# A change to a kernel

A Trainium2 kernel in Tile for eight cores. Each change is traced through the code before it is run; then its result is given, and at the end why.

## The inputs

From the reference program:

~~~python
kernel_name = 'mk_adj_preln_d2_adj_256_6af9d3'
~~~

The reference program's inputs, by name, type and shape, before any split over the cores:

~~~text
x: bfloat16 [128, 128, 256]
adj: bfloat16 [128, 128, 128]
L0_gnn_weight: bfloat16 [256, 256]
L0_gnn_bias: bfloat16 [256]
L1_gnn_fc_w: bfloat16 [256, 2048]
L1_gnn_fc_b: bfloat16 [2048]
L1_gnn_q_w: bfloat16 [256, 1]
L1_gnn_q_b: bfloat16 [1]
L1_gnn_k_w: bfloat16 [256, 1]
L1_gnn_k_b: bfloat16 [1]
L1_gnn_fp_w: bfloat16 [2048, 256]
L1_gnn_fp_b: bfloat16 [256]
~~~

## The kernel

This version passes the check below. Lines that stand in the diff are not repeated here, as marked.

~~~python
import numpy as np
import concourse.bass as bass
import concourse.tile as tile
from concourse import mybir
from concourse.masks import make_identity
ACT = mybir.ActivationFunctionType
OP = mybir.AluOpType
AX = mybir.AxisListType
F32 = mybir.dt.float32
BF = mybir.dt.bfloat16
P = 128
NG = 16
GS = 4
H = 8
D = 256
SHIFT = 39.6
ALL8 = ("core_a", "core_b", "hbm")
def input_shard_spec():
    return {
        "x": (ALL8, None, None),
        "adj": (ALL8, None, None),
        "L1_gnn_fc_w": (None, ALL8),
        "L1_gnn_fc_b": (ALL8,),
        "L1_gnn_fp_w": (ALL8, None),
    }
def kernel(tc, ins, outs):
# ... lines 27 to 33 stand in the diff
        tc.tile_pool(name="io", bufs=1) as io,
# ... lines 35 to 311 stand in the diff
~~~

## The check

Each version is built for the chip and then run in the instruction-level simulator with its race detector on. The run must end, and the outputs must be finite and agree with the reference within bounds. A version can fail by a data race, a semaphore race, a deadlock, NaN or inf, wrong values, a read of memory that it has not written, or a refusal by the build. The simulator fills memory that was never written with NaN and refuses most reads of bytes that still belong to an earlier tile. Tile gives a tile its slot at its first write; tiles of one tag take their slots in the order in which the code first writes them, while other ready work may be reordered; a deadlock over slots is found when the kernel is built. The race detector takes semaphore waits and drains, with what follows from them, as order. Queue order serves between TensorE's matmuls and transposes, except in the row-tile case below; on another engine it does not order a compute instruction's write after an earlier compute instruction's read, whatever the distance. It also counts as data races, when nothing orders them, two engines on one PSUM bank and 32-partition quadrant, reads included; two matmuls from different row tiles of one tiling mode into one bank and quadrant; and two Pool instructions in which different Q7 cores both read or both write the same 16 partitions, the cores being counted from each operand's start partition. A wait on an engine's compute instruction covers its earlier compute instructions. Most reads of SBUF or PSUM bytes last written under another tensor's name are refused, padding included.

## Change 1, to the kernel above

~~~diff
--- before.py
+++ after.py
@@ -27,7 +27,8 @@
     nc = tc.nc
     x, adj, out = ins["x"], ins["adj"], outs[0]
     groups = [list(range(8))]
-    MC = D + 2
+    MQ = D + 2
+    MC = D + 4
     PS = bass.MemoryType.PSUM
     with (
         tc.tile_pool(name="const", bufs=1) as cp,
@@ -35,277 +36,422 @@
         tc.tile_pool(name="work", bufs=2) as wk,
         tc.tile_pool(name="dram", bufs=2, space=bass.MemoryType.DRAM) as dp,
         tc.tile_pool(name="ps", bufs=1, space=PS) as ps,
+        tc.manual_schedule(),
     ):
+        NW = NG // GS
+        xv = x.rearrange("g n d -> n g d")
+        av = adj.rearrange("g n m -> n g m")
+        ov = out.rearrange("(r g) n d -> n r g d", r=8)
+        xs = [io.tile([P, GS, D], BF, name=f"x{G}") for G in range(NW)]
+        ads = [io.tile([P, GS, P], BF, name=f"a{G}") for G in range(NW)]
+        fcw = cp.tile([P, 2, D], BF, name="fcw")
+        fpx = cp.tile([P, 2, MQ], BF, name="fpx")
+        fcb = cp.tile([P, 2], BF, name="fcb")
+        w0 = cp.tile([P, 2, D], BF, name="w0")
+        b0 = cp.tile([P, D], BF, name="b0")
+        fpbc = cp.tile([P, 2], BF, name="fpbc")
+        qkb = cp.tile([P, 2], BF, name="qkb")
+        nc.sync.dma_start(out=fcw[:], in_=ins["L1_gnn_fc_w"].rearrange("(c p) d -> p c d", p=P))
+        nc.scalar.dma_start(out=fpx[:, :, D:D + 1], in_=ins["L1_gnn_q_w"].rearrange("(c p) d -> p c d", p=P))
+        nc.sync.dma_start(out=fpx[:, :, 0:D], in_=ins["L1_gnn_fp_w"].rearrange("(c p) d -> p c d", p=P))
+        nc.scalar.dma_start(out=fpx[:, :, D + 1:D + 2], in_=ins["L1_gnn_k_w"].rearrange("(c p) d -> p c d", p=P))
+        nc.sync.dma_start(out=xs[0][:], in_=xv[:, 0:GS, :])
+        nc.scalar.dma_start(out=fcb[:], in_=ins["L1_gnn_fc_b"].rearrange("(c p) -> p c", p=P))
+        nc.sync.dma_start(out=ads[0][:], in_=av[:, 0:GS, :])
+        nc.sync.dma_start(out=w0[:], in_=ins["L0_gnn_weight"].rearrange("(c p) d -> p c d", p=P))
+        nc.sync.dma_start(out=b0[:], in_=ins["L0_gnn_bias"][:].unsqueeze(0).to_broadcast([P, D]))
+        nc.sync.dma_start(out=xs[1][:], in_=xv[:, GS:2 * GS, :])
+        nc.sync.dma_start(out=ads[1][:], in_=av[:, GS:2 * GS, :])
+        nc.sync.dma_start(out=fpbc[:], in_=ins["L1_gnn_fp_b"].rearrange("(c p) -> p c", p=P))
+        nc.sync.dma_start(out=qkb[:, 0:1], in_=ins["L1_gnn_q_b"][:].unsqueeze(0).to_broadcast([P, 1]))
+        nc.sync.dma_start(out=qkb[:, 1:2], in_=ins["L1_gnn_k_b"][:].unsqueeze(0).to_broadcast([P, 1]))
+        def loads_late():
+            for G in range(2, NW):
+                nc.sync.dma_start(out=xs[G][:], in_=xv[:, G * GS:(G + 1) * GS, :])
+                nc.sync.dma_start(out=ads[G][:], in_=av[:, G * GS:(G + 1) * GS, :])
         ident = cp.tile([P, P], BF, name="ident")
         make_identity(nc, ident[:])
         maskg = cp.tile([P, GS, P], BF, name="maskg")
         maskh = cp.tile([P, H, P], BF, name="maskh")
         mg = cp.tile([P, GS], F32, name="mg")
         mh = cp.tile([P, H], F32, name="mh")
-        nc.vector.reduce_sum(out=mg[:], in_=ident[:, 0:GS * H].rearrange("p (g h) -> p g h", h=H), axis=AX.X)
-        nc.vector.reduce_sum(out=mh[:], in_=ident[:, 0:GS * H].rearrange("p (g h) -> p h g", h=H), axis=AX.X)
-        nc.vector.tensor_copy(maskg[:], mg[:].unsqueeze(2).to_broadcast([P, GS, P]))
-        nc.vector.tensor_copy(maskh[:], mh[:].unsqueeze(2).to_broadcast([P, H, P]))
-        xs, ads = [], []
-        xv = x.rearrange("g n d -> n g d")
-        av = adj.rearrange("g n m -> n g m")
-        for G in range(NG // GS):
-            xt = io.tile([P, GS, D], BF, name=f"x{G}")
-            at = io.tile([P, GS, P], BF, name=f"a{G}")
-            xs.append(xt)
-            ads.append(at)
-        fcw = cp.tile([P, 2, D], BF, name="fcw")
-        fpx = cp.tile([P, 2, MC], BF, name="fpx")
-        fcb = cp.tile([P, 2], BF, name="fcb")
-        w0 = cp.tile([P, 2, D], BF, name="w0")
-        b0 = cp.tile([P, D], BF, name="b0")
-        fpb = cp.tile([P, D], BF, name="fpb")
-        qkb = cp.tile([P, 2], BF, name="qkb")
-        nc.sync.dma_start(out=fcw[:], in_=ins["L1_gnn_fc_w"].rearrange("(c p) d -> p c d", p=P))
-        nc.sync.dma_start(out=xs[0][:], in_=xv[:, 0:GS, :])
-        nc.scalar.dma_start(out=fpx[:, :, 0:D], in_=ins["L1_gnn_fp_w"].rearrange("(c p) d -> p c d", p=P))
-        nc.scalar.dma_start(out=ads[0][:], in_=av[:, 0:GS, :])
-        nc.gpsimd.dma_start(out=fpx[:, :, D:D + 1], in_=ins["L1_gnn_q_w"].rearrange("(c p) d -> p c d", p=P))
-        nc.gpsimd.dma_start(out=fpx[:, :, D + 1:D + 2], in_=ins["L1_gnn_k_w"].rearrange("(c p) d -> p c d", p=P))
-        nc.gpsimd.dma_start(out=fcb[:], in_=ins["L1_gnn_fc_b"].rearrange("(c p) -> p c", p=P))
-        nc.scalar.dma_start(out=w0[:], in_=ins["L0_gnn_weight"].rearrange("(c p) d -> p c d", p=P))
-        nc.sync.dma_start(out=b0[:], in_=ins["L0_gnn_bias"][:].unsqueeze(0).to_broadcast([P, D]))
-        nc.sync.dma_start(out=fpb[:], in_=ins["L1_gnn_fp_b"][:].unsqueeze(0).to_broadcast([P, D]))
-        nc.gpsimd.dma_start(out=qkb[:, 0:1], in_=ins["L1_gnn_q_b"][:].unsqueeze(0).to_broadcast([P, 1]))
-        nc.gpsimd.dma_start(out=qkb[:, 1:2], in_=ins["L1_gnn_k_b"][:].unsqueeze(0).to_broadcast([P, 1]))
-        for G in range(1, NG // GS):
-            nc.sync.dma_start(out=xs[G][:], in_=xv[:, G * GS:(G + 1) * GS, :])
-            nc.sync.dma_start(out=ads[G][:], in_=av[:, G * GS:(G + 1) * GS, :])
-        nhalf = cp.tile([P, NG], F32, name="nhalf")
+        b0h = cp.tile([P, D], BF, name="b0h")
+        fks = [cp.tile([P, 2, P], BF, name=f"fk{i}") for i in range(2)]
+        rsns = [cp.tile([P, P], BF, name=f"rsn{i}") for i in range(2)]
+        nhalf = cp.tile([P, GS], F32, name="nhalf")
         nc.gpsimd.memset(nhalf[:], -0.5)
-        b0h = cp.tile([P, D], BF, name="b0h")
-        nc.vector.tensor_scalar(out=b0h[:], in0=b0[:], scalar1=0.5, scalar2=None, op0=OP.add)
+        for i in range(2):
+            nc.gpsimd.memset(fks[i][:], 0.0)
+            nc.gpsimd.memset(rsns[i][:], 0.0)
+        def consts():
+            nc.vector.reduce_sum(out=mg[:], in_=ident[:, 0:GS * H].rearrange("p (g h) -> p g h", h=H), axis=AX.X)
+            nc.vector.reduce_sum(out=mh[:], in_=ident[:, 0:GS * H].rearrange("p (g h) -> p h g", h=H), axis=AX.X)
+            nc.vector.tensor_copy(maskg[:], mg[:].unsqueeze(2).to_broadcast([P, GS, P]))
+            nc.vector.tensor_copy(maskh[:], mh[:].unsqueeze(2).to_broadcast([P, H, P]))
         fct = cp.tile([P, 2, D], BF, name="fct")
-        ptw = ps.tile([P, 2, D], BF, name="ptw", tag="tp")
-        for dc in range(2):
-            for ic in range(2):
-                nc.tensor.transpose(ptw[:, dc, ic * P:(ic + 1) * P], fcw[:, ic, dc * P:(dc + 1) * P], ident[:])
-        nc.vector.tensor_copy(fct[:], ptw[:])
         fcbb = cp.tile([P, 2, P], BF, name="fcbb")
-        nc.vector.tensor_copy(fcbb[:], fcb[:].unsqueeze(2).to_broadcast([P, 2, P]))
-        msg = cp.tile([P, 3, MC], BF, name="msg")
-        for s in range(3):
-            pm = ps.tile([P, MC], F32, name="pm", tag="v", bufs=2)
+        msg = cp.tile([P, 2, MC], BF, name="msg")
+        mall = cp.tile([P, 8, 2, MC], BF, name="mall")
+        cb = cp.tile([P, D], F32, name="cb")
+        bqk = cp.tile([P, H, 2], F32, name="bqk")
+        def fold():
+            ptw = ps.tile([P, 2, D], BF, name="ptw", tag="tp")
             for dc in range(2):
-                lt = fct[:, dc, s * P:(s + 1) * P] if s < 2 else fcbb[:, dc, :]
-                nc.tensor.matmul(pm[:], lt, fpx[:, dc, :], start=dc == 0, stop=dc == 1)
-            nc.scalar.activation(msg[:, s, :], pm[:], ACT.Copy)
-        mall = cp.tile([P, 8, 3, MC], BF, name="mall")
-        with tc.collective(replica_groups=groups, shared_outs=[mall[:]], sems=1) as cc:
-            (recv,) = cc.sems
-            inc = cc.remote_dma_broadcast_einops(
-                mall[:].rearrange("p r s c -> p r (s c)"), msg[:].rearrange("p s c -> p (s c)"),
-                remote_sem=recv, repeat="R p f -> S p R f")
-            cc.wait_inc(recv, inc, acquire=[mall[:]])
-        cb = cp.tile([P, D], F32, name="cb")
-        nc.vector.reduce_sum(out=cb[:], in_=mall[:, :, 2, 0:D].rearrange("p h o -> p o h"), axis=AX.X)
-        nc.vector.tensor_tensor(out=cb[:], in0=cb[:], in1=fpb[:], op=OP.add)
-        bqk = cp.tile([P, H, 2], F32, name="bqk")
-        nc.vector.tensor_tensor(
-            out=bqk[:], in0=mall[:, :, 2, D:MC], in1=qkb[:].unsqueeze(1).to_broadcast([P, H, 2]), op=OP.add)
-        st = {}
-        def l0(G):
+                for ic in range(2):
+                    nc.tensor.transpose(ptw[:, dc, ic * P:(ic + 1) * P], fcw[:, ic, dc * P:(dc + 1) * P], ident[:])
+            nc.scalar.activation(fct[:], ptw[:], ACT.Copy)
+            nc.scalar.activation(fcbb[:], fcb[:].unsqueeze(2).to_broadcast([P, 2, P]), ACT.Copy)
+            for s in range(2):
+                pm = ps.tile([P, MC], F32, name="pm", tag="v", bufs=2)
+                for dc in range(2):
+                    nc.tensor.matmul(
+                        pm[:, 0:MQ], fct[:, dc, s * P:(s + 1) * P], fpx[:, dc, :], start=dc == 0, stop=dc == 1)
+                for dc in range(2):
+                    nc.tensor.matmul(
+                        pm[:, MQ:MQ + 1], fpx[:, dc, s * P:(s + 1) * P], fcb[:, dc:dc + 1],
+                        start=dc == 0, stop=dc == 1)
+                for dc in range(2):
+                    nc.tensor.matmul(
+                        pm[:, MQ + 1:MC], fcbb[:, dc, :], fpx[:, dc, D + s:D + s + 1],
+                        start=dc == 0, stop=dc == 1)
+                nc.scalar.activation(msg[:, s, :], pm[:], ACT.Copy)
+            with tc.collective(replica_groups=groups, shared_outs=[mall[:]], sems=1) as cc:
+                (recv,) = cc.sems
+                inc = cc.remote_dma_broadcast_einops(
+                    mall[:].rearrange("p r s c -> p r (s c)"), msg[:].rearrange("p s c -> p (s c)"),
+                    remote_sem=recv, repeat="R p f -> S p R f")
+                cc.wait_inc(recv, inc, acquire=[mall[:]])
+        def bias_qk():
+            nc.vector.tensor_tensor(
+                out=bqk[:], in0=mall[:, :, :, MC - 1], in1=qkb[:].unsqueeze(1).to_broadcast([P, H, 2]), op=OP.add)
+        def bias_row():
+            cbc = cp.tile([P, 2], F32, name="cbc")
+            nc.vector.reduce_sum(out=cbc[:], in_=mall[:, :, :, MQ].rearrange("p h c -> p c h"), axis=AX.X)
+            nc.vector.tensor_tensor(out=cbc[:], in0=cbc[:], in1=fpbc[:], op=OP.add)
+            cbb = cp.tile([P, 2, P], BF, name="cbb")
+            nc.vector.tensor_copy(cbb[:], cbc[:].unsqueeze(2).to_broadcast([P, 2, P]))
+            pcb = ps.tile([P, D], F32, name="pcb", tag="sm")
+            for oc in range(2):
+                nc.tensor.matmul(pcb[:, oc * P:(oc + 1) * P], cbb[:, oc, :], ident[:], start=True, stop=True)
+            nc.vector.tensor_copy(cb[:], pcb[:])
+        st = [dict() for _ in range(NW)]
+        def a_stats(G):
+            s = st[G]
             xg, ag = xs[G], ads[G]
-            s = st[G] = {}
             bn = wk.tile([P, GS, 6], F32, name="bn1")
             mv = wk.tile([P, GS, 2], F32, name="mv1")
+            rs1 = s["rs1"] = wk.tile([P, GS], F32, name="rs1")
+            r1 = s["r1"] = wk.tile([P, GS, D], BF, name="r1")
+            amax = s["amax"] = wk.tile([P, GS], F32, name="amax", bufs=3)
             for g in range(GS):
                 nc.vector.bn_stats(bn[:, g, :], xg[:, g, :])
                 nc.vector.bn_aggr(mv[:, g, :], bn[:, g, :])
-            rs1 = wk.tile([P, GS], F32, name="rs1")
-            nc.gpsimd.tensor_scalar(out=rs1[:], in0=mv[:, :, 1], scalar1=1e-5, scalar2=None, op0=OP.add)
-            nc.gpsimd.tensor_tensor(out=rs1[:], in0=rs1[:], in1=nhalf[:, 0:GS], op=OP.pow)
-            r1 = wk.tile([P, GS, D], BF, name="r1")
-            for g in range(GS):
                 nc.vector.tensor_scalar(
                     out=r1[:, g, :], in0=xg[:, g, :], scalar1=mv[:, g, 0:1], scalar2=0.0,
                     op0=OP.subtract, op1=OP.max)
-            amax = wk.tile([P, GS], F32, name="amax", bufs=3)
+            nc.gpsimd.tensor_scalar(out=rs1[:], in0=mv[:, :, 1], scalar1=1e-5, scalar2=None, op0=OP.add)
+            nc.gpsimd.tensor_tensor(out=rs1[:], in0=rs1[:], in1=nhalf[:], op=OP.pow)
             nc.vector.reduce_max(out=amax[:], in_=ag[:], axis=AX.X)
-            dd = wk.tile([P, GS, P], F32, name="dd")
+        def a_prep(G):
+            s = st[G]
+            dd = wk.tile([P, GS, P], F32, name="dd", bufs=1)
             nc.gpsimd.tensor_tensor(
-                out=dd[:], in0=ag[:], in1=amax[:].unsqueeze(2).to_broadcast([P, GS, P]), op=OP.subtract)
-            ab = wk.tile([P, GS, P], BF, name="ab")
+                out=dd[:], in0=ads[G][:], in1=s["amax"][:].unsqueeze(2).to_broadcast([P, GS, P]), op=OP.subtract)
+            is1 = s["is1"] = wk.tile([P, GS], F32, name="is1", bufs=3)
+            gt1 = s["gt1"] = wk.tile([P, GS], F32, name="gt1", bufs=3)
+            nc.gpsimd.tensor_scalar(out=is1[:], in0=s["amax"][:], scalar1=1.0, scalar2=None, op0=OP.is_equal)
+            nc.gpsimd.tensor_scalar(
+                out=gt1[:], in0=s["amax"][:], scalar1=1.0, scalar2=float(np.exp(SHIFT)), op0=OP.is_gt, op1=OP.mult)
+            xb = s["xb"] = wk.tile([P, GS, D], BF, name="xb")
+            nc.gpsimd.tensor_tensor(
+                out=xb[:], in0=xs[G][:], in1=b0h[:].unsqueeze(1).to_broadcast([P, GS, D]), op=OP.add)
+            ab = s["ab"] = wk.tile([P, GS, P], BF, name="ab")
             nc.scalar.activation(ab[:], dd[:], ACT.Exp, scale=1e7)
-            pt = ps.tile([P, 2, GS, P], BF, name="pt", tag="tp")
-            for g in range(GS):
-                nc.tensor.transpose(pt[:, 0, g, :], ag[:, g, :], ident[:])
-            for g in range(GS):
-                nc.tensor.transpose(pt[:, 1, g, :], ab[:, g, :], ident[:])
-            adjt = wk.tile([P, GS, P], BF, name="adjt")
-            nc.vector.tensor_tensor(
-                out=adjt[:], in0=pt[:, 0], in1=rs1[:].unsqueeze(2).to_broadcast([P, GS, P]), op=OP.mult)
-            abt = wk.tile([P, GS, P], BF, name="abt", bufs=3)
-            nc.scalar.activation(abt[:], pt[:, 1], ACT.Copy)
-            is1 = wk.tile([P, GS], F32, name="is1", bufs=3)
-            gt1 = wk.tile([P, GS], F32, name="gt1", bufs=3)
-            nc.gpsimd.tensor_scalar(out=is1[:], in0=amax[:], scalar1=1.0, scalar2=None, op0=OP.is_equal)
-            nc.gpsimd.tensor_scalar(
-                out=gt1[:], in0=amax[:], scalar1=1.0, scalar2=float(np.exp(SHIFT)), op0=OP.is_gt, op1=OP.mult)
-            xb = wk.tile([P, GS, D], BF, name="xb")
+        def a_tr(G):
+            s = st[G]
+            pt = s["pt"] = ps.tile([P, 2, GS, P], BF, name="pt", tag="tp")
+            for g in range(GS):
+                nc.tensor.transpose(pt[:, 0, g, :], ads[G][:, g, :], ident[:])
+            for g in range(GS):
+                nc.tensor.transpose(pt[:, 1, g, :], s["ab"][:, g, :], ident[:])
+        def a_trev(G):
+            s = st[G]
+            adjt = s["adjt"] = wk.tile([P, GS, P], BF, name="adjt")
+            nc.vector.tensor_tensor(
+                out=adjt[:], in0=s["pt"][:, 0], in1=s["rs1"][:].unsqueeze(2).to_broadcast([P, GS, P]), op=OP.mult)
+            abt = s["abt"] = wk.tile([P, GS, P], BF, name="abt", bufs=3)
+            nc.scalar.activation(abt[:], s["pt"][:, 1], ACT.Copy)
+            s["x1"] = wk.tile([P, GS, D], BF, name="x1", bufs=3)
+            s["r2"] = wk.tile([P, GS, D], BF, name="r2")
+            s["bn2"] = wk.tile([P, GS, 6], F32, name="bn2")
+            s["mv2"] = wk.tile([P, GS, 2], F32, name="mv2")
+            s["rs2"] = wk.tile([P, GS], F32, name="rs2", bufs=3)
+            s["r2t"] = wk.tile([P, GS, 2, P], BF, name="r2t")
+            s["hb"] = wk.tile([P, GS, D], F32, name="hb", bufs=3)
+        def a_pa(G, pr):
+            s = st[G]
+            pa = s["pa", pr] = ps.tile([P, 2, 2, P], F32, name="pa", tag="l0", bufs=2)
+            for j in range(2):
+                for ic in range(2):
+                    nc.tensor.matmul(
+                        pa[:, j, ic, :], s["r1"][:, 2 * pr + j, ic * P:(ic + 1) * P], s["adjt"][:, 2 * pr + j, :],
+                        start=True, stop=True)
+        def a_aht(G, pr):
+            s = st[G]
+            aht = s["aht", pr] = wk.tile([P, 2, 2, P], BF, name="aht")
+            nc.scalar.activation(aht[:], s["pa", pr][:], ACT.Copy)
+        def a_po(G, pr):
+            s = st[G]
+            po = s["po", pr] = ps.tile([P, 2, D], F32, name="po", tag="l0", bufs=2)
+            for j in range(2):
+                for ic in range(2):
+                    nc.tensor.matmul(
+                        po[:, j, :], s["aht", pr][:, j, ic, :], w0[:, ic, :], start=ic == 0, stop=ic == 1)
+        def a_x1(G, pr):
+            s = st[G]
+            nc.vector.tensor_tensor(
+                out=s["x1"][:, 2 * pr:2 * pr + 2, :], in0=s["po", pr][:], in1=s["xb"][:, 2 * pr:2 * pr + 2, :],
+                op=OP.add)
+        def a_ln2(G, g):
+            s = st[G]
+            nc.vector.bn_stats(s["bn2"][:, g, :], s["x1"][:, g, :])
+            nc.vector.bn_aggr(s["mv2"][:, g, :], s["bn2"][:, g, :])
+            nc.vector.tensor_scalar(
+                out=s["r2"][:, g, :], in0=s["x1"][:, g, :], scalar1=s["mv2"][:, g, 0:1], scalar2=0.0,
+                op0=OP.subtract, op1=OP.max)
+        def a_rs2(G):
+            s = st[G]
+            nc.gpsimd.tensor_scalar(out=s["rs2"][:], in0=s["mv2"][:, :, 1], scalar1=1e-5, scalar2=None, op0=OP.add)
+            nc.gpsimd.tensor_tensor(out=s["rs2"][:], in0=s["rs2"][:], in1=nhalf[:], op=OP.pow)
+        def a_pr2(G, pr):
+            s = st[G]
+            pr2 = s["pr2", pr] = ps.tile([P, 2, 2, P], BF, name="pr2", tag="tp")
+            for j in range(2):
+                for ic in range(2):
+                    nc.tensor.transpose(pr2[:, j, ic, :], s["r2"][:, 2 * pr + j, ic * P:(ic + 1) * P], ident[:])
+        def a_r2t(G, pr):
+            s = st[G]
+            nc.scalar.activation(s["r2t"][:, 2 * pr:2 * pr + 2], s["pr2", pr][:], ACT.Copy)
+        def a_hb(G):
+            s = st[G]
+            for g in range(GS):
+                nc.gpsimd.tensor_scalar(
+                    out=s["hb"][:, g, :], in0=s["r2"][:, g, :], scalar1=s["rs2"][:, g:g + 1], scalar2=0.0,
+                    op0=OP.mult, op1=OP.add)
             nc.gpsimd.tensor_tensor(
-                out=xb[:], in0=xg[:], in1=b0h[:].unsqueeze(1).to_broadcast([P, GS, D]), op=OP.add)
-            x1 = wk.tile([P, GS, D], BF, name="x1", bufs=3)
-            bn2 = wk.tile([P, GS, 6], F32, name="bn2")
-            mv2 = wk.tile([P, GS, 2], F32, name="mv2")
-            r2 = wk.tile([P, GS, D], BF, name="r2", bufs=3)
-            for pr in range(GS // 2):
-                pa = ps.tile([P, 2, 2, P], F32, name="pa", tag="l0", bufs=2)
-                for j in range(2):
-                    for ic in range(2):
-                        nc.tensor.matmul(
-                            pa[:, j, ic, :], r1[:, 2 * pr + j, ic * P:(ic + 1) * P], adjt[:, 2 * pr + j, :],
-                            start=True, stop=True)
-                aht = wk.tile([P, 2, 2, P], BF, name="aht")
-                nc.scalar.activation(aht[:], pa[:], ACT.Copy)
-                po = ps.tile([P, 2, D], F32, name="po", tag="l0", bufs=2)
-                for j in range(2):
-                    for ic in range(2):
-                        nc.tensor.matmul(po[:, j, :], aht[:, j, ic, :], w0[:, ic, :], start=ic == 0, stop=ic == 1)
-                nc.vector.tensor_tensor(
-                    out=x1[:, 2 * pr:2 * pr + 2, :], in0=po[:], in1=xb[:, 2 * pr:2 * pr + 2, :], op=OP.add)
-            for g in range(GS):
-                nc.vector.bn_stats(bn2[:, g, :], x1[:, g, :])
-                nc.vector.bn_aggr(mv2[:, g, :], bn2[:, g, :])
-                nc.vector.tensor_scalar(
-                    out=r2[:, g, :], in0=x1[:, g, :], scalar1=mv2[:, g, 0:1], scalar2=0.0,
-                    op0=OP.subtract, op1=OP.max)
-            rs2 = wk.tile([P, GS], F32, name="rs2", bufs=3)
-            nc.gpsimd.tensor_scalar(out=rs2[:], in0=mv2[:, :, 1], scalar1=1e-5, scalar2=None, op0=OP.add)
-            nc.gpsimd.tensor_tensor(out=rs2[:], in0=rs2[:], in1=nhalf[:, 0:GS], op=OP.pow)
-            pr2 = ps.tile([P, GS, 2, P], BF, name="pr2", tag="tp")
+                out=s["hb"][:], in0=s["hb"][:], in1=cb[:].unsqueeze(1).to_broadcast([P, GS, D]), op=OP.add)
+        def b_pq(G):
+            s = st[G]
+            pq = s["pq"] = ps.tile([P, GS, H, 2], F32, name="pq", tag="sm")
             for g in range(GS):
                 for ic in range(2):
-                    nc.tensor.transpose(pr2[:, g, ic, :], r2[:, g, ic * P:(ic + 1) * P], ident[:])
-            r2t = wk.tile([P, GS, 2, P], BF, name="r2t", bufs=3)
-            nc.scalar.activation(r2t[:], pr2[:], ACT.Copy)
-            hb = wk.tile([P, GS, D], F32, name="hb", bufs=3)
-            for g in range(GS):
-                nc.gpsimd.tensor_scalar(
-                    out=hb[:, g, :], in0=r2[:, g, :], scalar1=rs2[:, g:g + 1], scalar2=0.0, op0=OP.mult, op1=OP.add)
-            nc.gpsimd.tensor_tensor(
-                out=hb[:], in0=hb[:], in1=cb[:].unsqueeze(1).to_broadcast([P, GS, D]), op=OP.add)
-            s.update(x1=x1, rs2=rs2, r2t=r2t, hb=hb, abt=abt, is1=is1, gt1=gt1)
-        def l1a(G):
-            s = st[G]
-            r2t, rs2 = s["r2t"], s["rs2"]
-            pq = ps.tile([P, GS, H, 2], F32, name="pq", tag="sm")
-            for g in range(GS):
-                for ic in range(2):
-                    nc.tensor.matmul(pq[:, g], r2t[:, g, ic, :], mall[:, :, ic, D:MC], start=ic == 0, stop=ic == 1)
-            kq = wk.tile([P, GS, H, 2], F32, name="kq")
-            nc.vector.tensor_tensor(
-                out=kq[:].rearrange("p g h t -> p g (h t)"), in0=pq[:].rearrange("p g h t -> p g (h t)"),
-                in1=rs2[:].unsqueeze(2).to_broadcast([P, GS, 2 * H]), op=OP.mult)
+                    nc.tensor.matmul(
+                        pq[:, g], s["r2t"][:, g, ic, :], mall[:, :, ic, D:MQ], start=ic == 0, stop=ic == 1)
+        def b_kq(G):
+            s = st[G]
+            kq = s["kq"] = wk.tile([P, GS, H, 2], F32, name="kq")
+            nc.vector.tensor_tensor(
+                out=kq[:].rearrange("p g h t -> p g (h t)"), in0=s["pq"][:].rearrange("p g h t -> p g (h t)"),
+                in1=s["rs2"][:].unsqueeze(2).to_broadcast([P, GS, 2 * H]), op=OP.mult)
             nc.vector.tensor_tensor(
                 out=kq[:].rearrange("p g h t -> p g (h t)"), in0=kq[:].rearrange("p g h t -> p g (h t)"),
                 in1=bqk[:].rearrange("p h t -> p (h t)").unsqueeze(1).to_broadcast([P, GS, 2 * H]), op=OP.add)
-            fk = wk.tile([P, 2, P], BF, name="fk")
-            nc.gpsimd.memset(fk[:], 0.0)
-            eq = wk.tile([P, GS, H], F32, name="eq")
+        def b_exp(G):
+            s = st[G]
+            fk, kq = fks[G % 2], s["kq"]
+            e01 = s["e01"] = wk.tile([P, GS, H], F32, name="e01")
+            eq = s["eq"] = wk.tile([P, GS, H], F32, name="eq")
+            nc.scalar.activation(e01[:], kq[:, :, :, 1], ACT.Exp, scale=0.01)
+            nc.scalar.activation(eq[:], kq[:, :, :, 0], ACT.Exp, scale=0.99)
             nc.scalar.activation(
                 fk[:, 0, 0:GS * H].rearrange("p (g h) -> p g h", h=H), kq[:, :, :, 1], ACT.Exp, scale=0.99)
-            nc.scalar.activation(eq[:], kq[:, :, :, 0], ACT.Exp, scale=0.99)
-            e01 = wk.tile([P, GS, H], F32, name="e01")
-            nc.scalar.activation(e01[:], kq[:, :, :, 1], ACT.Exp, scale=0.01)
+        def b_fk(G):
+            s = st[G]
+            fk, eq = fks[G % 2], s["eq"]
+            gsc = s["gsc"] = wk.tile([P, GS, H], F32, name="gsc")
+            nc.vector.tensor_tensor(
+                out=gsc[:], in0=s["e01"][:], in1=s["rs2"][:].unsqueeze(2).to_broadcast([P, GS, H]), op=OP.mult)
             nc.vector.tensor_tensor(
                 out=eq[:], in0=eq[:], in1=s["is1"][:].unsqueeze(2).to_broadcast([P, GS, H]), op=OP.mult)
             nc.vector.tensor_tensor(
                 out=fk[:, 1, 0:GS * H].rearrange("p (g h) -> p g h", h=H), in0=eq[:],
                 in1=s["gt1"][:].unsqueeze(2).to_broadcast([P, GS, H]), op=OP.add)
-            e01b = wk.tile([P, GS, H], BF, name="e01b")
-            nc.gpsimd.tensor_copy(e01b[:], e01[:])
-            gsc = wk.tile([P, GS, H], F32, name="gsc")
-            nc.vector.tensor_tensor(
-                out=gsc[:], in0=e01[:], in1=rs2[:].unsqueeze(2).to_broadcast([P, GS, H]), op=OP.mult)
-            pf = ps.tile([P, 2, P], BF, name="pf", tag="tp")
+            e01b = s["e01b"] = wk.tile([P, GS, H], BF, name="e01b")
+            nc.gpsimd.tensor_copy(e01b[:], s["e01"][:])
+        def b_pf(G):
+            s = st[G]
+            pf = s["pf"] = ps.tile([P, 2, P], BF, name="pf", tag="tp")
             for j in range(2):
-                nc.tensor.transpose(pf[:, j, :], fk[:, j, :], ident[:])
-            lk = wk.tile([P, GS, P], BF, name="lk")
-            nc.vector.tensor_tensor(
-                out=lk[:], in0=maskg[:], in1=pf[:, 0:1, :].to_broadcast([P, GS, P]), op=OP.mult)
-            rf = wk.tile([P, H, P], BF, name="rf")
-            nc.vector.tensor_tensor(
-                out=rf[:], in0=maskh[:], in1=pf[:, 1:2, :].to_broadcast([P, H, P]), op=OP.mult)
-            en = wk.tile([P, GS, H, P], BF, name="en")
-            psm = ps.tile([P, GS, H], F32, name="psm", tag="sm")
-            for g in range(GS):
-                for hh in range(2):
-                    py = ps.tile([P, 4, P], F32, name="py", tag="y", bufs=2)
-                    nc.tensor.matmul(py[:], lk[:, g, :], rf[:, 4 * hh:4 * hh + 4, :], start=True, stop=True)
-                    nc.vector.scalar_tensor_tensor(
-                        out=en[:, g, 4 * hh:4 * hh + 4, :], in0=py[:], scalar=1.0,
-                        in1=s["abt"][:, g:g + 1, :].to_broadcast([P, 4, P]), op0=OP.max, op1=OP.mult)
-                for h in range(H):
-                    nc.tensor.matmul(psm[:, g, h:h + 1], en[:, g, h, :], e01b[:, g, h:h + 1], start=True, stop=True)
-            rsn = wk.tile([P, P], BF, name="rsn")
-            nc.gpsimd.memset(rsn[:], 0.0)
+                nc.tensor.transpose(pf[:, j, :], fks[G % 2][:, j, :], ident[:])
+        def b_lr(G):
+            s = st[G]
+            lk = s["lk"] = wk.tile([P, GS, P], BF, name="lk")
+            nc.vector.tensor_tensor(
+                out=lk[:], in0=maskg[:], in1=s["pf"][:, 0:1, :].to_broadcast([P, GS, P]), op=OP.mult)
+            rf = s["rf"] = wk.tile([P, H, P], BF, name="rf")
+            nc.vector.tensor_tensor(
+                out=rf[:], in0=maskh[:], in1=s["pf"][:, 1:2, :].to_broadcast([P, H, P]), op=OP.mult)
+            s["en"] = wk.tile([P, GS, H, P], BF, name="en")
+            s["psm"] = ps.tile([P, GS, H], F32, name="psm", tag="sm")
+        def b_py(G, g, hh):
+            s = st[G]
+            py = s["py", g, hh] = ps.tile([P, 4, P], F32, name="py", tag="y", bufs=2)
+            nc.tensor.matmul(py[:], s["lk"][:, g, :], s["rf"][:, 4 * hh:4 * hh + 4, :], start=True, stop=True)
+        def b_en(G, g, hh):
+            s = st[G]
+            nc.vector.scalar_tensor_tensor(
+                out=s["en"][:, g, 4 * hh:4 * hh + 4, :], in0=s["py", g, hh][:], scalar=1.0,
+                in1=s["abt"][:, g:g + 1, :].to_broadcast([P, 4, P]), op0=OP.max, op1=OP.mult)
+        def b_sum(G, g):
+            s = st[G]
+            for h in range(H):
+                nc.tensor.matmul(
+                    s["psm"][:, g, h:h + 1], s["en"][:, g, h, :], s["e01b"][:, g, h:h + 1], start=True, stop=True)
+        def b_rs(G):
+            s = st[G]
+            rsn = rsns[G % 2]
             with nc.allow_low_precision(reason="softmax reciprocal feeds a bf16 matmul operand"):
-                nc.vector.reciprocal(rsn[:, 0:GS * H], psm[:].rearrange("p g h -> p (g h)"))
-            pn = ps.tile([P, P], BF, name="pn", tag="tp")
+                nc.vector.reciprocal(rsn[:, 0:GS * H], s["psm"][:].rearrange("p g h -> p (g h)"))
+            pn = ps.tile([P, P], BF, name="pn", tag="sm")
             nc.tensor.transpose(pn[:], rsn[:], ident[:])
             rst = wk.tile([GS * H, P], BF, name="rst")
             nc.vector.tensor_copy(rst[:], pn[0:GS * H, :])
             rd = dp.tile([GS * H, P], BF, name="rd")
             nc.sync.dma_start(out=rd[:], in_=rst[:])
-            rsb = wk.tile([P, GS, H * P], BF, name="rsb")
+            rsb = s["rsb"] = wk.tile([P, GS, H * P], BF, name="rsb", bufs=1)
             nc.sync.dma_start(
                 out=rsb[:].rearrange("p g f -> p (g f)"),
                 in_=rd[:].rearrange("a b -> (a b)").unsqueeze(0).to_broadcast([P, GS * H * P]))
-            for g in range(GS):
-                nc.vector.tensor_tensor(
-                    out=en[:, g].rearrange("p h n -> p (h n)"), in0=en[:, g].rearrange("p h n -> p (h n)"),
-                    in1=rsb[:, g], op=OP.mult)
-            s.update(en=en, gsc=gsc)
-        def l1b(G):
-            s = st[G]
-            r2t, gsc, en = s["r2t"], s["gsc"], s["en"]
-            for pr in range(GS // 2):
-                vs = []
-                for j in range(2):
-                    g = 2 * pr + j
-                    v = wk.tile([P, H, D], BF, name="v", bufs=6)
-                    for hp in range(H // 2):
-                        pv = ps.tile([P, 2, D], F32, name="pv", tag="v", bufs=2)
-                        for ic in range(2):
-                            nc.tensor.matmul(
-                                pv[:], r2t[:, g, ic, :], mall[:, 2 * hp:2 * hp + 2, ic, 0:D],
-                                start=ic == 0, stop=ic == 1)
-                        for k in range(2):
-                            h = 2 * hp + k
-                            nc.scalar.activation(v[:, h, :], pv[:, k, :], ACT.Copy, scale=gsc[:, g, h:h + 1])
-                    vs.append(v)
-                pav = ps.tile([P, 2, D], F32, name="pav", tag="l0", bufs=2)
-                for j in range(2):
-                    for h in range(H):
-                        nc.tensor.matmul(
-                            pav[:, j, :], en[:, 2 * pr + j, h, :], vs[j][:, h, :], start=h == 0, stop=h == H - 1)
-                t = wk.tile([P, 2, D], F32, name="t")
-                nc.vector.tensor_tensor(out=t[:], in0=pav[:], in1=s["hb"][:, 2 * pr:2 * pr + 2, :], op=OP.add)
-                th = t
-                nc.scalar.activation(th[:], t[:], ACT.Tanh, scale=0.5)
-                o = wk.tile([P, 2, D], BF, name="o", bufs=3)
-                nc.vector.scalar_tensor_tensor(
-                    out=o[:], in0=th[:], scalar=0.5, in1=s["x1"][:, 2 * pr:2 * pr + 2, :], op0=OP.mult, op1=OP.add)
-                idx = G * 2 + pr
-                ev = io.tile([P, 8, 2, D], BF, name="ev", bufs=4)
-                with tc.collective(replica_groups=groups, shared_outs=[ev[:]], sems=1) as cc:
-                    (recv,) = cc.sems
-                    inc = cc.remote_dma_broadcast_einops(
-                        ev[:].rearrange("p r g d -> p r (g d)"), o[:].rearrange("p g d -> p (g d)"),
-                        remote_sem=recv, repeat="R p f -> S p R f")
-                    cc.wait_inc(recv, inc, acquire=[ev[:]])
-                ov = out.rearrange("(r g) n d -> n r g d", r=8)
-                for j in range(2):
-                    nc.sync.dma_start(out=ov[:, :, 2 * idx + j, :], in_=ev[:, :, j, :])
-        l0(0)
-        for G in range(NG // GS):
-            l1a(G)
-            if G + 1 < NG // GS:
-                l0(G + 1)
-            l1b(G)
+        def b_norm(G, g):
+            s = st[G]
+            e = s["en"][:, g].rearrange("p h n -> p (h n)")
+            nc.vector.tensor_tensor(out=e, in0=e, in1=s["rsb"][:, g], op=OP.mult)
+        def v_mm(G, g, hp):
+            s = st[G]
+            if hp == 0:
+                s["v", g] = wk.tile([P, H, D], BF, name="v", bufs=8)
+            pv = s["pv", g, hp] = ps.tile([P, 2, D], F32, name="pv", tag="v", bufs=2)
+            for ic in range(2):
+                nc.tensor.matmul(
+                    pv[:], s["r2t"][:, g, ic, :], mall[:, 2 * hp:2 * hp + 2, ic, 0:D],
+                    start=ic == 0, stop=ic == 1)
+        def v_ev(G, g, hp):
+            s = st[G]
+            for k in range(2):
+                h = 2 * hp + k
+                nc.scalar.activation(
+                    s["v", g][:, h, :], s["pv", g, hp][:, k, :], ACT.Copy, scale=s["gsc"][:, g, h:h + 1])
+        def c_av(G, g):
+            s = st[G]
+            pr, j = divmod(g, 2)
+            if j == 0:
+                s["pav", pr] = ps.tile([P, 2, D], F32, name="pav", tag="l0", bufs=2)
+            for h in range(H):
+                nc.tensor.matmul(
+                    s["pav", pr][:, j, :], s["en"][:, g, h, :], s["v", g][:, h, :], start=h == 0, stop=h == H - 1)
+        def c_t(G, pr):
+            s = st[G]
+            t = s["t", pr] = wk.tile([P, 2, D], F32, name="t")
+            nc.vector.tensor_tensor(out=t[:], in0=s["pav", pr][:], in1=s["hb"][:, 2 * pr:2 * pr + 2, :], op=OP.add)
+        def c_tanh(G, pr):
+            t = st[G]["t", pr]
+            nc.scalar.activation(t[:], t[:], ACT.Tanh, scale=0.5)
+        def c_o(G, pr):
+            s = st[G]
+            o = s["o", pr] = wk.tile([P, 2, D], BF, name="o", bufs=3)
+            nc.vector.scalar_tensor_tensor(
+                out=o[:], in0=s["t", pr][:], scalar=0.5, in1=s["x1"][:, 2 * pr:2 * pr + 2, :],
+                op0=OP.mult, op1=OP.add)
+        def c_send(G, pr):
+            s = st[G]
+            ev = s["ev", pr] = io.tile([P, 8, 2, D], BF, name="ev", bufs=4)
+            with tc.collective(replica_groups=groups, shared_outs=[ev[:]], sems=1) as cc:
+                (recv,) = cc.sems
+                inc = cc.remote_dma_broadcast_einops(
+                    ev[:].rearrange("p r g d -> p r (g d)"), s["o", pr][:].rearrange("p g d -> p (g d)"),
+                    remote_sem=recv, repeat="R p f -> S p R f")
+                cc.wait_inc(recv, inc, acquire=[ev[:]])
+        def c_out(G, pr):
+            idx = G * 2 + pr
+            for j in range(2):
+                nc.sync.dma_start(out=ov[:, :, 2 * idx + j, :], in_=st[G]["ev", pr][:, :, j, :])
+        events = []
+        def at(t, fn, *a):
+            events.append((t, len(events), fn, a))
+        def stage_a(G, t):
+            at(t, a_tr, G)
+            at(t + 0.6, a_trev, G)
+            at(t + 1.5, a_pa, G, 0)
+            at(t + 1.8, a_aht, G, 0)
+            at(t + 2.0, a_pa, G, 1)
+            at(t + 2.5, a_aht, G, 1)
+            at(t + 2.9, a_po, G, 0)
+            at(t + 3.4, a_x1, G, 0)
+            at(t + 3.6, a_po, G, 1)
+            at(t + 4.1, a_x1, G, 1)
+            for g in range(GS):
+                at(t + 4.2 + 0.6 * g, a_ln2, G, g)
+            at(t + 5.6, a_pr2, G, 0)
+            at(t + 6.0, a_r2t, G, 0)
+            at(t + 6.6, a_rs2, G)
+            at(t + 7.0, a_pr2, G, 1)
+            at(t + 7.4, a_r2t, G, 1)
+            at(t + 7.6, a_hb, G)
+        def stage_b(G, t, step):
+            at(t, b_pq, G)
+            at(t + 0.3, b_kq, G)
+            at(t + 0.7, b_exp, G)
+            at(t + 1.2, b_fk, G)
+            at(t + 1.7, b_pf, G)
+            at(t + 2.0, b_lr, G)
+            for i in range(8):
+                g, hh = divmod(i, 2)
+                tt = t + 2.6 + step * i
+                at(tt, b_py, G, g, hh)
+                at(tt + 0.3, b_en, G, g, hh)
+                if hh:
+                    at(tt + 1.3, b_sum, G, g)
+            at(t + 2.6 + step * 7 + 1.4, b_rs, G)
+        def stage_v(G, t, step):
+            for u in range(16):
+                g, hp = divmod(u, 4)
+                at(t + step * u, v_mm, G, g, hp)
+                at(t + step * u + 0.5, v_ev, G, g, hp)
+        def stage_c(G, t, step):
+            for g in range(GS):
+                at(t + 0.6 * g, b_norm, G, g)
+                at(t + 0.8 + step * g, c_av, G, g)
+                if g % 2:
+                    tt = t + 0.8 + step * g + 1.2
+                    at(tt, c_t, G, g // 2)
+                    at(tt + 0.6, c_tanh, G, g // 2)
+                    at(tt + 1.2, c_o, G, g // 2)
+                    at(tt + 1.5, c_send, G, g // 2)
+                    at(tt + 7.0, c_out, G, g // 2)
+        at(2.9, fold)
+        at(3.0, consts)
+        at(3.2, lambda: nc.vector.tensor_scalar(
+            out=b0h[:], in0=b0[:], scalar1=0.5, scalar2=None, op0=OP.add))
+        at(3.7, a_stats, 0)
+        at(4.0, a_prep, 0)
+        stage_a(0, 7.0)
+        at(10.0, loads_late)
+        at(8.5, a_stats, 1)
+        at(8.6, a_prep, 1)
+        at(12.5, bias_qk)
+        at(13.9, bias_row)
+        T = [14.0, 29.0, 48.0, 67.0, 83.0]
+        for k in range(-1, NW):
+            t = T[k + 1]
+            if k + 1 < NW:
+                stage_b(k + 1, t, 1.1)
+                stage_v(k + 1, t + 1.8, 0.9)
+            if k >= 0:
+                stage_c(k, t + 0.5, 2.0)
+            if k + 2 < NW:
+                stage_a(k + 2, t + 5.0)
+            if k + 3 < NW:
+                at(t + 13.0, a_stats, k + 3)
+                at(t + 14.5, a_prep, k + 3)
+        for _, _, fn, a in sorted(events, key=lambda e: e[:2]):
+            fn(*a)
~~~

### Trace

1. The hunks, in the diff's order.
 - `MQ = D + 2` (258) and `MC = D + 4` (260) widen `msg`; `fpx` keeps `MQ`.
 - `tc.manual_schedule()` is added, so the written order becomes the issue order.
 - The loads move to the sync and scalar queues. `fpb` becomes `fpbc` [P,2]. `loads_late` is called at 10.0.
 - `fks` and `rsns` become fixed pairs, zeroed once.
 - `fold` drops the third slab and adds columns 258 and 259. `bias_qk` and `bias_row` rebuild `bqk` and `cb`, with a new `pcb` in tag `sm`.
 - The work is cut into `a_*`, `b_*`, `v_*` and `c_*` functions. `pr2` is split in two, `pn` moves to `sm`, `r2`/`r2t` go to two slots, `rsb` to one and `v` to eight.
 - The `at` events are sorted by time and then by index, and called in that order.

2. PSUM space. `tp` 1 (`pt` is 2·4·128·2 = 2048 B), `v` 2, `sm` 1, `l0` 2, `y` 2: eight banks. The Trainium skill's PSUM page gives eight banks of 2 KiB per partition. `pm` is 260·4 = 1040 B and `pcb` 1024 B. Everything fits.

3. Folding. Does the second `start` in `pm` destroy columns 0:258? The Trainium skill's PSUM page states that such a matmul clears bits over the bank but not data. Each of the three groups is finished before the next begins, so the data stay. Column `MQ` of slab s holds the sum over k of `fpx[k, s*P+p]·fcb[k]`, which is the bias column for partition p. Column 259 holds the q share (s=0) or the k share (s=1), because `fpx[:, dc, D + s:D + s + 1]` selects it. `msg` is written to its full width, 260, before the broadcast.

4. Bias. `bias_row` sums `mall[:, :, :, MQ]` over the ranks and adds `fpbc`. A product with `ident` then gives cb[m,n] = cbc[n]. `bias_qk` reads `MC - 1` = 259, giving [P,8,2]. Both follow `fold` (2.9), at 12.5 and 13.9, and `a_hb(0)` at 14.6 follows `cb`. The values are sound.

5. Event times for group 0. `stage_a(0, 7.0)`:
 - `a_tr` 7.0, `a_trev` 7.6
 - `a_pa` 8.5 and 9.0, `a_po` 9.9 and 10.6, `a_x1` 10.4 and 11.1
 - `a_ln2` 11.2, 11.8, 12.4, 13.0
 - `a_pr2(0,0)` 12.6, `a_r2t(0,0)` 13.0, `a_rs2` 13.6
 - `a_pr2(0,1)` 14.0, `a_r2t(0,1)` 14.4, `a_hb` 14.6

 The main loop begins at k = -1 with `t = T[0]` = 14.0 and calls `stage_b(0, 14.0, 1.1)`: `b_pq` 14.0, `b_kq` 14.3, `b_exp` 14.7.

6. Is `r2t` complete when `b_pq(0)` is called? `a_pr2(0,1)` and `b_pq(0)` both stand at 14.0, and the lower index goes first, so the order is `a_pr2(0,1)`, `b_pq(0)`, `b_kq(0)` (14.3), `a_r2t(0,1)` (14.4). `b_pq` loops `for g in range(GS)` over `s["r2t"][:, g, ic, :]`. For g = 0 and 1 the bytes come from `a_r2t(0,0)` at 13.0. For g = 2 and 3 the only writer is `nc.scalar.activation(s["r2t"][:, 2 * pr:2 * pr + 2], s["pr2", pr][:], ACT.Copy)` with pr = 1, which is traced later.

7. Can the dependency tracking rescue this? It follows traced order: at the matmul there is no earlier write of those bytes to wait on, and the later activation becomes a write after a read, made to wait for the matmul. The stale read is therefore fixed on every schedule. No memset covers `r2t`. It is the first use of the tag's first slot (`r2t(1)` first comes at 19 + 6.0 = 25.0), so the bytes have never been written.

8. Does the same occur in later groups? `stage_a(1, 19)` has its last `a_r2t` at 26.4 and `b_pq(1)` comes at 29. `stage_a(2, 34)` ends its copies at 41.4, before 48. `stage_a(3, 53)` ends them at 60.4, before 67. Only group 0 is affected.

9. Slots, since a cycle would be met already at the build.
 - `tp`: `pr2(0,1)` 14.0/14.4, `pf(0)` 15.7/16.0, `pt(1)` 19.0/19.6; in the next span `pf(1)` 30.7/31.0, `pt(2)` 34.0/34.6, `pr2(2)` 39.6/40.0 and 41.0/41.4. Each is read before the next is written.
 - `sm`: `pcb` 13.9, `pq(0)` 14.0/14.3, `psm(0)` first at 14 + 2.6 + 1.1 + 1.3 = 19.0, last read at 25.7 in `b_rs`, then `pn`. No overlap.
 - `l0`: the second `pav` of group 0 lives from 34.3 to 37.5. Meanwhile `pa` 35.5/35.8, `pa` 36.0/36.5 and `po` 36.9/37.4 pass one at a time. With slots taken from a free pool the other bank serves them.
 - `v` and `y` in PSUM: reads follow writes by 0.5 and 0.3, with steps of 0.9 and 1.1.

10. SBUF slots. `rsb` (one): written at 25.7, read 29.5 to 31.3, rewritten at 40.7. `en` (two): group 2 begins at 50.9, and group 0 ends at 36.3. `r2t` (two): group 2 begins at 40.0, and group 0's last `v_mm` is at 15.8 + 13.5 = 29.3. `v` (eight): group 2 begins at 49.8, after group 0's `c_av` at 36.3. `x1` (three): group 3 at 56.4, after group 0's `c_o` at 38.7. No cycle appears.

11. Other first reads. `gsc(0)` is written at 15.2 and `v_ev` first reads it at 16.3. `b0h` (3.2) precedes `a_prep(0)` (4.0). `fks` and `rsns` have all columns zeroed before their parts are rewritten. `loads_late` (10.0) precedes `a_stats(2)` (27.0). These close.

12. Weighing. One certain fault remains: `b_pq(0)` takes stationary operands for g = 2 and 3 from bytes of `r2t` that nothing has written. They hold the simulator's NaN fill, so a report through NaN is the neighbouring form of the same fault. By cause it is a read of unwritten memory, met in the simulator. A slot cycle in `l0` would come sooner but is not supported by the free-pool allocation. The forecast is a failure by an unwritten read.

Verdict before the run: it reads memory that it has not written, or goes out of bounds (chance of passing: 4 in 100).

### Result

The version read memory that it had not written, or went out of bounds.

~~~text
concourse.bass_interp.WorkerFailure: Worker process crashed during simulation: 1 (exit code 1), 4 (exit code 1), 5 (exit code 1), 6 (exit code 1)
Worker 1 raised RuntimeError: Attempt to read data for sbuf tensor r2t_246 (id: 55) accessed memory that's uninitialized
(The other workers' errors are in this exception's `raised`, and on stderr.)
~~~

## Trying a fix

Step 6 found it. Worker 1's `r2t_246`, an SBUF tensor, is group 0's `r2t`: `b_pq(0)` at 14.0 reads its g = 2 and 3 before `a_r2t(0,1)` at 14.4. Starting `stage_a(0, ...)` at 6.4 moves that copy to 13.8 and leaves `T` alone.

~~~diff
--- before.py
+++ after.py
@@ -435,5 +435,5 @@
         at(3.7, a_stats, 0)
         at(4.0, a_prep, 0)
-        stage_a(0, 7.0)
+        stage_a(0, 6.4)
         at(10.0, loads_late)
         at(8.5, a_stats, 1)
~~~

Both halves of `r2t` are now written, at 12.4 and 13.8, before `b_pq(0)`. `a_hb(0)` comes at 14.0, still after `bias_row` at 13.9, and `a_tr(0)` at 6.4 still follows `a_prep(0)` at 4.0. No tile or byte is added, and bank `tp` passes from `pr2` to `pf` as before. The build already accepted the later interleaving; a value error or race further on, hidden by the early crash, is the main risk. Chance of passing: 88 in 100.

The patched version passed the check.

The run confirms the cause and cures the fault: group 0's copies into `r2t` now precede `b_pq(0)`, so Tile makes its matmuls wait for them, and no memset is needed. The patched version was not run on a chip. It gives up 0.6 of the 3.0 that the schedule leaves between `a_prep(0)` and `a_tr(0)`, and the placing of group 0's last copy among the first steps of `stage_b`. Later entries of `T` would serve as well.

## Why change 1 failed

The deciding rule is how Tile tracks dependencies: traced order fixes what a read waits for, and a write traced later waits for the read instead. The passing kernel was safe because `l0(0)` ran `nc.scalar.activation(r2t[:], pr2[:], ACT.Copy)` whole before `l1a(0)`.

A chip (not run) would be harmed: by the program's order the matmul takes leftover SBUF bytes and gives wrong scores for g = 2 and 3 of group 0.

The trace in hindsight. The forecast was right. Step 6 decided it, and step 7 gave why no wait could mend it.

Step 10 is false in one number: "`v` (eight): group 2 begins at 49.8". That is `v_mm`, which calls `tile()` and writes `pv`; `v` is first written by `v_ev` at 48 + 1.8 + 0.5 = 50.3. Group 0's last `c_av` at 36.3 still precedes it.

Step 9 closed the `l0` slots on the builder's free pool. The patched version leaves `T` alone, so `stage_c` and the later `stage_a` keep their times; its pass settles that doubt, and the folded bias agrees with the reference within bounds.

To carry over. When a kernel is rewritten as timed events sorted into issue order, compare each consumer's place in the sorted order, ties included, with its last partial producer's, above all for the first group, whose times are set by separate constants.
